# A change to a kernel

A Trainium2 kernel in Tile. Each change is traced through the code before it is run; then its result is given, and at the end why.

## The inputs

From the reference program:

~~~python
kernel_name = 'mk_adaln_ffn_d1_seqx_r4_5d9a81'
~~~

The reference program's inputs, by name, type and shape:

~~~text
x: float32 [32, 256, 256]
fside_BxSxS_0: float32 [32, 256, 256]
itok_B_18_1004: int32 [32]
L0_cond_Wq: float32 [256, 256]
L0_cond_bq: float32 [256]
L0_cond_Wk: float32 [256, 256]
L0_cond_bk: float32 [256]
L0_cond_Wv: float32 [256, 256]
L0_cond_bv: float32 [256]
L0_cond_Wo: float32 [256, 256]
L0_cond_bo: float32 [256]
L0_cond_b_prev: float32 [1, 1, 256]
L0_cond_b_self: float32 [1, 1, 256]
L0_ffn_wqkv: float32 [2, 256, 1536]
L0_ffn_q_scale: float32 [2, 64]
L0_ffn_k_scale: float32 [2, 64]
L0_ffn_wo: float32 [2, 512, 256]
L0_ffn_ln_g: float32 [2, 256]
L0_ffn_ln_b: float32 [2, 256]
L0_ffn_w1: float32 [2, 256, 1364]
L0_ffn_b1: float32 [2, 1364]
L0_ffn_w2: float32 [2, 682, 256]
L0_ffn_b2: float32 [2, 256]
~~~

## The kernel

This version passes the check below.

~~~python
from contextlib import ExitStack
import re
from heapq import heappop, heappush
import numpy as np
import concourse.bass as bass
import concourse.tile as tile
from concourse import mybir
from concourse._compat import with_exitstack
F32 = mybir.dt.float32
BF16 = mybir.dt.bfloat16
I32 = mybir.dt.int32
AF = mybir.ActivationFunctionType
ALU = mybir.AluOpType
AX = mybir.AxisListType
PSUM = bass.MemoryType.PSUM
P = 128
S = 256
D = 256
G = 2
T = G * S
NT = T // P
CH, CD = 16, 16
FH, FD = 8, 64
INNER = FH * FD
HID = int(D * 4 * 2 / 3)
NJ = (HID + P - 1) // P
DEPTH = 2
WINDOW = 128
QK_SCALE = 8.0
BIG = 2.0**100
C_ID = 0
C_MASK = C_ID + P
C_SEL = C_MASK + 3 * P
C_ONE = C_SEL + 8
C_IOTA = C_ONE + 2
C_COLS = C_IOTA + S
def shape_constants():
    misc = np.zeros((P, C_COLS), np.float32)
    misc[:, C_ID : C_ID + P] = np.eye(P, dtype=np.float32)
    q, k = np.arange(P)[:, None], np.arange(P)[None, :]
    own = np.where(k > q, -BIG, 0.0)
    before = np.where(q > k, -BIG, 0.0)
    misc[:, C_MASK : C_MASK + 3 * P] = np.concatenate([own, before, own], 1)
    misc[:, C_IOTA : C_IOTA + S] = np.arange(S, dtype=np.float32)
    p = np.arange(P)
    misc[:, C_ONE] = np.where(p % 32 == CD, 1.0, 0.0)
    misc[:, C_ONE + 1] = np.where(p % 32 == CD + 1, 1.0, 0.0)
    for i in range(8):
        misc[CD * i : CD * i + CD, C_SEL + i] = 1.0
    half = np.arange(0, FD, 2, dtype=np.float32)
    inv = (1.0 / np.float32(10000.0) ** (half / np.float32(FD))).astype(np.float32)
    t = np.arange(S, dtype=np.float32)
    freqs = t[:, None] * inv[None, :]
    freqs = np.concatenate([freqs, freqs], 1)
    base = ((half + np.float32(0.4 * FD)) / np.float32(1.4 * FD)).astype(np.float32)
    power = (t - S // 2) / np.float32(WINDOW // 2)
    scale = base[None, :] ** power[:, None]
    scale = np.concatenate([scale, scale], 1)
    cos, sin = np.cos(freqs), np.sin(freqs)
    sin = np.concatenate([-sin[:, : FD // 2], sin[:, FD // 2 :]], 1)
    rope = np.stack(
        [cos * scale * QK_SCALE, sin * scale * QK_SCALE, cos / scale, sin / scale], 1
    )
    return misc, np.ascontiguousarray(rope.astype(np.float32))
class Tile:
    def __init__(self, name, shape, pool=None, real=None):
        self.name, self.shape, self.pool, self.real = name, tuple(shape), pool, real
        self.log, self.nodes, self.left = [], set(), 0
class View:
    def __init__(self, tile_, shape, box, axes, steps=()):
        self.tile, self.shape, self.box, self.axes, self.steps = tile_, shape, box, axes, steps
    def __getitem__(self, index):
        index = index if isinstance(index, tuple) else (index,)
        box, axes, shape = list(self.box), self.axes and [], []
        for n, size in enumerate(self.shape):
            i = index[n] if n < len(index) else slice(None)
            whole = isinstance(i, slice)
            lo, hi, step = i.indices(size) if whole else (i, i + 1, 1)
            if whole:
                shape.append(len(range(lo, hi, step)))
            if self.axes:
                a = self.axes[n]
                b0, _, bs = box[a]
                box[a] = (b0 + lo * bs, b0 + (hi - 1) * bs + 1, bs * step)
                if whole:
                    axes.append(a)
        return View(self.tile, tuple(shape), tuple(box), axes, (*self.steps, ("__getitem__", (index,), {})))
    def rearrange(self, pattern, **sizes):
        left, right = (
            [g.split() for g in re.findall(r"\(([^)]*)\)|(\S+)", side) for g in [g[0] or g[1]]]
            for side in pattern.split("->")
        )
        for group, size in zip(left, self.shape):
            rest = size
            for name in group:
                rest //= sizes.get(name, 1)
            for name in group:
                sizes.setdefault(name, rest)
        shape = tuple(int(np.prod([sizes[name] for name in g])) for g in right)
        given = {k: v for k, v in sizes.items() if any(k in g and len(g) > 1 for g in left)}
        return View(self.tile, shape, self.box, None, (*self.steps, ("rearrange", (pattern,), given)))
    def unsqueeze(self, n):
        shape = (*self.shape[:n], 1, *self.shape[n:])
        return View(self.tile, shape, self.box, None, (*self.steps, ("unsqueeze", (n,), {})))
    def to_broadcast(self, shape):
        return View(
            self.tile, tuple(shape), self.box, None, (*self.steps, ("to_broadcast", (list(shape),), {}))
        )
    def get(self):
        ap = self.tile.real
        for name, args, kw in self.steps:
            ap = getattr(ap, name)(*args, **kw)
        return ap
def meet(a, b):
    return all(
        p[0] < q[1] and q[0] < p[1] and not (p[2] == q[2] > 1 and (p[0] - q[0]) % p[2])
        for p, q in zip(a, b)
    )
def inside(a, b):
    return all(q[2] == 1 and q[0] <= p[0] and p[1] <= q[1] for p, q in zip(a, b))
class Node:
    def __init__(self, engine, unit, number):
        self.engine, self.unit, self.number = engine, unit or self, number
        self.ops, self.cost, self.table = [], 0.0, None
        self.after, self.then, self.ready, self.tiles = set(), [], 0.0, set()
class Plan:
    HOP = {"PE": 0.22, "V": 0.13, "S": 0.13, "G": 0.15, "D": 0.05}
    def __init__(self, tc, engines, pools, make):
        self.tc, self.engines, self.pools, self.make = tc, engines, pools, make
        self.nodes, self.units, self.unit_, self.group, self.place = [], [], None, 0, 0.0
        self.stage, self.stages, self.done = 0, {}, set()
    def tile(self, pool, name, shape):
        return self.view(Tile(name, shape, pool))
    def kept(self, real, shape):
        return self.view(Tile(None, shape, None, real))
    def view(self, t):
        return View(t, t.shape, tuple((0, n, 1) for n in t.shape), list(range(len(t.shape))))
    def node(self, engine, unit):
        n = Node(engine, unit, len(self.nodes))
        self.nodes.append(n)
        return n
    def unit(self, kind="full", streams=1, after=()):
        u = self.unit_ = self.node("PE", None)
        u.kind, u.streams, u.group, u.feeds, u.takes = kind, streams, self.group, {}, {}
        u.place, u.weight, u.stage = self.place, 0.0, self.stage
        self.stages.setdefault(self.stage, []).append(u)
        for other in after:
            self.edge(other, u)
        self.units.append(u)
        return u
    def edge(self, a, b):
        if a is not b and a not in b.after:
            b.after.add(a)
            a.then.append(b)
    def touch(self, node, v, writes):
        t = v.tile
        for box, other, wrote in t.log:
            if other is not node and (writes or wrote) and meet(box, v.box):
                self.edge(other, node)
                if other.unit.stage != node.unit.stage or (
                    not node.unit.ops and other.unit is not node.unit
                ):
                    self.edge(other, node.unit)
        if writes:
            t.log = [e for e in t.log if not inside(e[0], v.box)]
        t.log.append((v.box, node, writes))
        if t.pool:
            if not t.nodes:
                node.unit.takes[t.pool] = node.unit.takes.get(t.pool, 0) + 1
            t.nodes.add(node)
            node.tiles.add(t)
    def record(self, engine, name, args, kw):
        u = self.unit_
        values = [*args, *kw.values()]
        views = [v for v in values if isinstance(v, View)]
        out = kw.get("out", args[0] if args else None)
        outs = [v for v in (out, kw.get("accum_out")) if isinstance(v, View)]
        size = max([int(np.prod(v.shape[1:])) for v in views], default=1)
        if engine == "PE":
            node, wide = u, int(np.prod(out.shape[1:]))
            cost = (2 if name == "transpose" else 4) * wide / 2400 / u.streams
            cost = max(cost, 0.2) if wide < 64 else cost
            u.weight += cost * (1.0 if u.streams == 1 or u.kind == "cols" else 1.0 / u.streams)
            u.place += cost
            self.place += cost
        else:
            node = self.node(engine, u)
            cost, node.table = self.price(engine, name, args, kw, size)
            self.edge(u, node)
            u.feeds[engine] = u.feeds.get(engine, 0.0) + cost
        node.cost += cost
        node.ops.append((name, args, kw))
        for v in views:
            if not any(v is o for o in outs):
                self.touch(node, v, False)
        for v in outs:
            self.touch(node, v, True)
        return node
    def price(self, engine, name, args, kw, size):
        if engine in "VX":
            extra = {"scalar_tensor_tensor": 0.07, "tensor_tensor_reduce": 0.02}.get(name, 0.0)
            return 0.065 + extra + size / 960, "any" if engine == "X" else None
        if engine == "S":
            func = args[2] if name == "activation" else None
            table = "exp" if func is AF.Exp else "gelu" if func is AF.Gelu else "any"
            return 0.11 + size / 1400 + 0.1 * ("accum_out" in kw) + 0.1 * (table == "gelu"), table
        if engine == "G":
            power = any(v is ALU.pow for v in args)
            return (0.35 + 0.158 * size if power else 0.1 + 0.00215 * size), None
        return 0.06, None
    REST = {"D": 2.2}
    def run(self, policy):
        now, order = {e: 0.0 for e in "VSGD"}, []
        waiting = {e: [] for e in "VSGD"}
        room = dict(self.pools)
        freed, wakes = [], []
        units, self.backlog = [], {e: 0.0 for e in "VSGDX"}
        left = {n: len(n.after) for n in self.nodes}
        self.kind, self.table, pe, blocked = "full", "any", 0.0, 0.0
        self.begin()
        self.tick, self.filled, self.warm = 0, 0.0, False
        for n in self.nodes:
            for t in n.tiles:
                t.left = len(t.nodes)
        self.idle = self.switches = self.cold = 0.0
        def put(n):
            if n.engine == "PE":
                units.append(n)
                return
            if n.engine == "X":
                self.backlog["X"] -= n.cost
                n.engine = min("VS", key=lambda e: max(now[e], n.ready) + sum(m.cost for m in waiting[e]))
                self.backlog[n.engine] += n.cost
            waiting[n.engine].append(n)
        def ended(n, end):
            for m in n.then:
                left[m] -= 1
                m.ready = max(m.ready, end + (0.0 if m.engine == n.engine else self.HOP[n.engine]))
                if not left[m]:
                    put(m)
            heappush(wakes, end + self.HOP[n.engine])
            for t in n.tiles:
                t.left -= 1
                if not t.left:
                    heappush(freed, (end + self.HOP[n.engine], t.pool))
        for n in self.nodes:
            if not left[n]:
                put(n)
        todo = len(self.nodes)
        while todo:
            starts = [
                (max(now[e], min(n.ready for n in waiting[e])), e) for e in "VSGD" if waiting[e]
            ]
            if units:
                starts.append((max(pe, blocked, min(u.ready for u in units)), "PE"))
            if not starts:
                raise RuntimeError("the plan is stuck")
            t, e = min(starts)
            while freed and freed[0][0] <= t:
                p = heappop(freed)[1]
                room[p] += 1
                self.coming[p] -= 1
            if e != "PE":
                ready = [n for n in waiting[e] if n.ready <= t]
                n = min(ready, key=lambda n: self.rank(n, e))
                waiting[e].remove(n)
                cost = n.cost
                if e == "S" and n.table not in ("any", self.table):
                    self.table, cost = n.table, cost + 1.28
                now[e] = t + cost
                self.backlog[e] -= n.cost
                order.append(n)
                todo -= 1
                ended(n, t + cost + self.REST.get(e, 0.0))
                continue
            ready = [
                u for u in units
                if u.ready <= t and all(room[p] >= k for p, k in u.takes.items())
            ]
            self.time, self.room = t, room
            u = policy(self, ready) if ready else None
            if u is None:
                while wakes and wakes[0] <= t:
                    heappop(wakes)
                later = [u.ready for u in units if u.ready > t] + wakes[:1] + [f[0] for f in freed[:1]]
                later += [s for s, x in starts if x != "PE" and s >= t]
                if not later:
                    raise RuntimeError(f"no unit can start: {room} {[u.takes for u in units[:5]]}")
                blocked = max(min(later), t + 1e-6)
                continue
            units.remove(u)
            for p, k in u.takes.items():
                room[p] -= k
            self.idle += t - pe if pe and u.cost else 0.0
            pe = self.stream(u, t)
            for x, k in u.feeds.items():
                self.backlog[x] += k
            self.started(u)
            order.append(u)
            todo -= 1
            ended(u, pe)
        self.finish = pe
        return order
    def begin(self):
        for u in self.units:
            u.gives = {}
        for t in {t for n in self.nodes for t in n.tiles}:
            last = max((n.unit for n in t.nodes), key=lambda u: u.number)
            last.gives[t.pool] = last.gives.get(t.pool, 0) + 1
        self.left = {s: list(units) for s, units in self.stages.items()}
        self.demands, self.active, self.coming = {}, [], dict.fromkeys(self.pools, 0)
    def demand(self, units):
        need, net = {}, {}
        for u in units:
            for p, k in u.takes.items():
                net[p] = net.get(p, 0) - k
                need[p] = max(need.get(p, 0), -net[p])
            for p, k in u.gives.items():
                net[p] = net.get(p, 0) + k
        return need, net
    def started(self, u):
        s = u.stage
        self.left[s].remove(u)
        for p, k in u.gives.items():
            self.coming[p] += k
        if s not in self.active:
            self.active.append(s)
            self.active.sort()
        if self.left[s]:
            self.demands[s] = self.demand(self.left[s])
        else:
            self.active.remove(s)
            del self.left[s]
    def safe(self, u):
        room = {p: k + self.coming[p] for p, k in self.room.items()}
        room["bank"] = self.pools["bank"]
        for p, k in u.takes.items():
            room[p] -= k
        for p, k in u.gives.items():
            room[p] += k
        todo = [(s, self.demands[s]) for s in self.active if s != u.stage]
        todo.append((u.stage, self.demand([o for o in self.left[u.stage] if o is not u])))
        todo.sort(key=lambda item: item[0])
        while todo:
            seen = set()
            for item in todo:
                s, (need, net) = item
                if s[0] not in seen and all(room[p] >= k for p, k in need.items() if p != "bank"):
                    break
                seen.add(s[0])
            else:
                return False
            todo.remove(item)
            for p, k in net.items():
                room[p] += k
        return True
    TICK, FULL = 10.24 / 3, 1.275
    def stream(self, u, t):
        if u.kind != self.kind and u.cost:
            self.switches += 1
            t += 0.1 if "cols" in (u.kind, self.kind) and u.kind != "full" else 0.2
            self.kind = u.kind
        if not u.cost:
            return t
        work, share = u.cost, u.weight / u.cost
        while work > 1e-9:
            n = int(t / self.TICK)
            if n != self.tick:
                self.warm = n == self.tick + 1 and self.filled >= self.FULL
                self.tick, self.filled = n, 0.0
            speed = 1.0 if self.warm else 0.5
            part = min(work, ((n + 1) * self.TICK - t) * speed + 1e-6)
            self.filled += part * share
            self.cold += part / speed - part
            t += part / speed
            work -= part
        return t
    def rank(self, n, e):
        return n.ready + (2.0 if e == "S" and n.table not in ("any", self.table) else 0.0)
    def issue(self, order):
        def real(v):
            if not isinstance(v, View):
                return v
            if v.tile.real is None:
                v.tile.real = self.make(v.tile.pool, v.tile.name, v.tile.shape)
            return v.get()
        for n in order:
            for name, args, kw in n.ops:
                if n.engine in "VS" and name == "copy":
                    name = "tensor_copy" if n.engine == "V" else "copy"
                ins = getattr(self.engines[n.engine], name)(
                    *[real(v) for v in args], **{k: real(v) for k, v in kw.items()}
                )
                self.tc.keep_in_program_order(ins)
class Engine:
    def __init__(self, plan, name):
        self.plan, self.name = plan, name
    def __getattr__(self, method):
        return lambda *args, **kw: self.plan.record(self.name, method, args, kw)
T2, T4, E3, SM = 12, 13, 8, 24
@with_exitstack
def tile_kernel(ctx: ExitStack, tc: tile.TileContext, a: dict, out: bass.AP):
    nc = tc.nc
    x, f = a["x"], a["fside_BxSxS_0"]
    B = x.shape[0]
    NG = B // G
    const = ctx.enter_context(tc.tile_pool(name="const", bufs=1))
    ps = ctx.enter_context(tc.tile_pool(name="ps", bufs=1, space=PSUM))
    pools = {"t2": T2, "t4": T4, "e3": E3, "sm": SM, "bank": 8}
    homes = {
        n: ps if n == "bank" else ctx.enter_context(tc.tile_pool(name=n, bufs=k))
        for n, k in pools.items()
    }
    count = iter(range(1 << 30))
    def make(pool, name, shape):
        return homes[pool].tile(
            list(shape), F32, tag=pool, name=f"{name}_{next(count)}", bufs=pools[pool]
        )
    engines = {"PE": nc.tensor, "V": nc.vector, "S": nc.scalar, "G": nc.gpsimd, "D": nc.sync}
    plan = Plan(tc, engines, pools, make)
    pe, vec, act, pool, dma, either = (Engine(plan, n) for n in ("PE", "V", "S", "G", "D", "X"))
    def kept(name, shape, dtype=F32):
        return plan.kept(const.tile(list(shape), dtype, name=name), shape)
    def sb2(name, *shape):
        return plan.tile("t2", name, shape)
    def sb4(name, *shape):
        return plan.tile("t4", name, shape)
    def sb15(name, *shape):
        return plan.tile("e3", name, shape)
    def sm(name, *shape):
        return plan.tile("sm", name, shape)
    def bank(name, *shape):
        return plan.tile("bank", name, shape or (P, 512))
    def ld(dst, src):
        return dma.dma_start(out=dst, in_=src)
    plan.stage = (-1, 0)
    plan.unit()
    misc = kept("misc", (P, C_IOTA))
    ld(misc, a["c_misc"][:, 0:C_IOTA])
    ident = misc[:, C_ID : C_ID + P]
    mask = misc[:, C_MASK : C_MASK + 3 * P]
    sel = misc[:, C_SEL : C_SEL + 8]
    mean_w = kept("mean_w", (P, P))
    vec.memset(mean_w, 1.0 / D)
    minus_half = kept("minus_half", (P, FH))
    vec.memset(minus_half, -0.5)
    loaded = {}
    def load_sequence(n, after=()):
        plan.unit(after=after)
        loaded[n] = [sb2(name, P, 2, D) for name in ("ft", "xt")]
        for dst, src in zip(loaded[n], (f, x)):
            ld(dst, src[n].rearrange("(t p) d -> p t d", p=P))
    load_sequence(0)
    plan.unit()
    def weight(name, src, cols):
        t = kept(name, (P, 2, cols))
        ld(t, src.rearrange("(c p) e -> p c e", p=P))
        return t
    wq, wk, wv = (weight(f"w{n}", a[f"L0_cond_W{n}"], D) for n in "qkv")
    def column(src, name, cols):
        t = kept(name, (P, cols))
        ld(t, src.rearrange("(c p) -> p c", p=P))
        return t
    b_prev = column(a["L0_cond_b_prev"].rearrange("a b d -> (a b d)"), "b_prev", 2)
    b_self = column(a["L0_cond_b_self"].rearrange("a b d -> (a b d)"), "b_self", 2)
    bq = column(a["L0_cond_bq"], "bq", 2)
    bk = column(a["L0_cond_bk"], "bk", 2)
    bv = kept("bv", (P, D))
    ld(bv, a["L0_cond_bv"].partition_broadcast(P))
    lens_i = kept("lens_i", (B, 1), I32)
    ld(lens_i, a["itok_B_18_1004"].rearrange("(b c) -> b c", c=1))
    lens = kept("lens", (B, 1))
    vec.tensor_copy(lens, lens_i)
    iota = sb2("iota", B, S)
    ld(iota, a["c_misc"][0:B, C_IOTA : C_IOTA + S])
    behind = kept("behind", (B, S))
    vec.tensor_scalar(behind, iota, lens, -BIG, ALU.is_ge, ALU.mult)
    qh, kh = kept("qh", (P, G, 4, S)), kept("kh", (P, G, 4, S))
    vh = kept("vh", (P, G, 2, CH, 32))
    for t, col in ((qh, 0), (kh, 1)):
        pool.tensor_copy(
            t.rearrange("p b g t -> p (b g t)"),
            misc[:, C_ONE + col : C_ONE + col + 1].to_broadcast([P, 4 * T]),
        )
    pool.memset(vh, 0.0)
    pool.memset(vh[:, :, :, :, CD : CD + 1], 1.0)
    plan.unit()
    pb = bank("bias", P, 6)
    for n, (w, b) in enumerate(((wq, b_self), (wk, b_self), (wk, b_prev))):
        for j in range(2):
            for c in range(2):
                pe.matmul(
                    pb[:, 2 * n + j : 2 * n + j + 1],
                    lhsT=w[:, c, j * P : (j + 1) * P],
                    rhs=b[:, c : c + 1],
                    start=(c == 0),
                    stop=(c == 1),
                )
    bias_q, bias_ks, bias_kp = (kept(n, (P, 2)) for n in ("bias_q", "bias_ks", "bias_kp"))
    for n, (t, b) in enumerate(((bias_q, bq), (bias_ks, bk), (bias_kp, bk))):
        vec.tensor_tensor(t, pb[:, 2 * n : 2 * n + 2], b, ALU.add)
    stream = [kept(f"stream{i}", (P, 2, G, S + 1)) for i in range(2)]
    for t in stream:
        vec.memset(t[:, :, :, 0:1], 0.0)
    load_sequence(1)
    plan.unit()
    wo = weight("wo", a["L0_cond_Wo"], D)
    bo = column(a["L0_cond_bo"], "bo", 2)
    rope0 = sb2("rope0", P, 2, 4, FD)
    ld(rope0, a["c_rope"].rearrange("(t p) j d -> p t j d", p=P))
    wqkv, wout, w1, w1t, w2, rope, lg, lb, b1, b2 = ([] for _ in range(10))
    full = HID // P
    last = HID - full * P
    for l in range(DEPTH):
        wqkv.append(weight(f"wqkv{l}", a["L0_ffn_wqkv"][l], 3 * INNER))
        r = kept(f"rope{l + 1}", (P, 2, 4, FD))
        h = FD // 2
        for n, name in enumerate(("q_scale", "k_scale")):
            sc = sb2("qks", P, FD)
            ld(sc, a[f"L0_ffn_{name}"][l].partition_broadcast(P))
            for t in range(2):
                vec.tensor_tensor(r[:, t, 2 * n, :], rope0[:, t, 2 * n, :], sc, ALU.mult)
                for to, of in ((slice(0, h), slice(h, FD)), (slice(h, FD), slice(0, h))):
                    vec.tensor_tensor(
                        r[:, t, 2 * n + 1, to], rope0[:, t, 2 * n + 1, to], sc[:, of], ALU.mult
                    )
        rope.append(r)
        t = kept(f"wout{l}", (P, INNER // P, D))
        ld(t, a["L0_ffn_wo"][l].rearrange("(c p) e -> p c e", p=P))
        wout.append(t)
        w1.append(weight(f"w1{l}", a["L0_ffn_w1"][l], 2 * HID))
        lg.append(column(a["L0_ffn_ln_g"][l], f"lg{l}", 2))
        lb.append(column(a["L0_ffn_ln_b"][l], f"lb{l}", 2))
        b2.append(column(a["L0_ffn_b2"][l], f"b2{l}", 2))
        t = kept(f"b1{l}", (P, 2, NJ))
        vec.memset(t, 0.0)
        for i in range(2):
            v = a["L0_ffn_b1"][l, i * HID : (i + 1) * HID]
            ld(t[:, i, 0:full], v[0 : full * P].rearrange("(c p) -> p c", p=P))
            ld(
                t[i * FD : i * FD + last, 0, full : full + 1],
                v[full * P : HID].rearrange("(p c) -> p c", c=1),
            )
        b1.append(t)
        t = kept(f"w1t{l}", (P, 2, P))
        pool.memset(t, 0.0)
        for i in range(2):
            pool.tensor_copy(
                t[:, :, i * FD : i * FD + last], w1[l][:, :, i * HID + full * P : (i + 1) * HID]
            )
        w1t.append(t)
        t = kept(f"w2{l}", (P, NJ, D))
        ld(t[:, 0:full, :], a["L0_ffn_w2"][l, 0 : full * P].rearrange("(c p) e -> p c e", p=P))
        ld(t[0:last, full, :], a["L0_ffn_w2"][l, full * P : HID])
        w2.append(t)
        plan.unit()
        pb = bank("b1", P, 2, NJ)
        chunks = [(i, j, w1[l][:, :, i * HID + j * P :]) for i in range(2) for j in range(full)]
        for i, j, w in chunks + [(0, full, w1t[l])]:
            for c in range(2):
                pe.matmul(
                    pb[:, i, j : j + 1],
                    lhsT=w[:, c, 0:P],
                    rhs=lb[l][:, c : c + 1],
                    start=(c == 0),
                    stop=(c == 1),
                )
        for i in range(2):
            part = b1[l][:, i, 0 : NJ - i]
            vec.tensor_tensor(part, part, pb[:, i, 0 : NJ - i], ALU.add)
    def projected(name, w, j, src):
        plan.unit()
        pm = bank(name, P, S)
        for c in range(2):
            pe.matmul(
                pm,
                lhsT=w[:, c, j * P : (j + 1) * P],
                rhs=src[:, c, :],
                start=(c == 0),
                stop=(c == 1),
            )
        return pm
    def turned_tiles(name, src):
        plan.unit()
        dst, pt = sb2(name, P, 2, S), bank("turn", P, 2, S)
        for c in range(2):
            for t in range(2):
                pe.transpose(
                    pt[:, c, t * P : (t + 1) * P], src[:, t, c * P : (c + 1) * P], ident
                )
        either.copy(dst, pt)
        return dst
    def prepared(n, b):
        ft, xt = loaded.pop(n)
        fT, xT = turned_tiles("fT", ft), turned_tiles("xT", xt)
        for i in range(4):
            r = 32 * i + CD
            ld(
                kh[r : r + 1, b, :, :],
                behind[n : n + 1, :].unsqueeze(1).to_broadcast([1, 4, S]),
            )
        def spread(dst, src):
            for m in range(8):
                r = 32 * (m % 4)
                ld(dst[r : r + CD, b, m // 4 :: 2, :], src[CD * m : CD * m + CD, :, :])
        qc, kc, prod = sb2("qc", P, 2, S), sb2("kc", P, 2, S), sb2("prod", P, 2, S)
        for j in range(2):
            pm = projected("cq", wq, j, fT)
            act.activation(qc[:, j, :], pm, AF.Identity, bias=bias_q[:, j : j + 1])
        spread(qh, qc)
        for j in range(2):
            pm = projected("ck", wk, j, xT)
            act.activation(kc[:, j, :], pm, AF.Identity, bias=bias_kp[:, j : j + 1])
        spread(kh, kc)
        for j in range(2):
            pm = projected("cs", wk, j, fT)
            vec.scalar_tensor_tensor(
                prod[:, j, :], pm, bias_ks[:, j : j + 1], qc[:, j, :], ALU.add, ALU.mult
            )
        vs = sb2("vs", P, 2, D)
        for t in range(2):
            plan.unit()
            pm = bank("vals")
            for i, src in enumerate((xT, fT)):
                for c in range(2):
                    pe.matmul(
                        pm[:, i * D : (i + 1) * D],
                        lhsT=src[:, c, t * P : (t + 1) * P],
                        rhs=wv[:, c, :],
                        start=(c == 0),
                        stop=(c == 1),
                    )
            vec.tensor_tensor(
                vh[:, b, t, :, 0:CD],
                pm[:, 0:D].rearrange("p (h d) -> p h d", h=CH),
                bv.rearrange("p (h d) -> p h d", h=CH),
                ALU.add,
            )
            vec.tensor_tensor(vs[:, t, :], pm[:, D : 2 * D], bv, ALU.add)
        plan.unit()
        pf = bank("self", P, 2, CH)
        for t in range(2):
            for j in range(2):
                pe.matmul(
                    pf[:, t, 8 * j : 8 * j + 8],
                    lhsT=prod[:, j, t * P : (t + 1) * P],
                    rhs=sel,
                    start=True,
                    stop=True,
                )
        nself = sm("nself", P, 2, CH)
        vec.tensor_scalar(nself, pf, -0.25, None, ALU.mult)
        return vs, nself
    def conditioned(b, vs, nself, res):
        mx = sm("mx", P, 2, CH)
        for g in range(4):
            plan.unit("rows", 4)
            sc = [bank("S", P, 2, S) for _ in range(4)]
            for t in range(2):
                for i in range(4):
                    r = 32 * i
                    pe.matmul(
                        sc[i][:, t, :],
                        lhsT=qh[r : r + CD + 1, b, g, t * P : (t + 1) * P],
                        rhs=kh[r : r + CD + 1, b, g, :],
                        start=True,
                        stop=True,
                    )
            for i in range(4):
                vec.tensor_reduce(mx[:, :, 4 * g + i], sc[i], AX.X, ALU.max)
        nm, es = sm("nm", P, 2, CH), sm("es", P, 2, CH)
        vec.scalar_tensor_tensor(nm, mx, -0.25, nself, ALU.mult, ALU.min)
        pool.tensor_tensor(es, nm, nself, ALU.subtract)
        act.activation(es, es, AF.Exp)
        plan.unit()
        pt = bank("nmT", P, 2, P)
        for t in range(2):
            pe.transpose(pt[0:CH, t, :], nm[:, t, :], ident)
        rows = sb2("rows", CH, S)
        act.activation(rows, pt[0:CH].rearrange("h t q -> h (t q)"), AF.Copy, scale=4.0)
        for i in range(4):
            r = 32 * i + CD + 1
            ld(qh[r : r + 1, b, :, :], rows[i::4, :])
        oh = sb4("oh", P, 4, S)
        for g in range(4):
            plan.unit("rows", 4)
            sc = [bank("ST", P, 2, S) for _ in range(4)]
            for k in range(2):
                for i in range(4):
                    r = 32 * i
                    pe.matmul(
                        sc[i][:, k, :],
                        lhsT=kh[r : r + CD + 2, b, g, k * P : (k + 1) * P],
                        rhs=qh[r : r + CD + 2, b, g, :],
                        start=True,
                        stop=True,
                    )
            eT = [sb2("eT", P, 2, S) for _ in range(4)]
            for i in range(4):
                act.activation(eT[i], sc[i], AF.Exp, scale=0.25)
            plan.unit("cols", 4)
            acc = bank("AV", P, S)
            for k in range(2):
                for i in range(4):
                    pe.matmul(
                        acc[32 * i : 32 * i + 32, :],
                        lhsT=vh[:, b, k, 4 * g + i, :],
                        rhs=eT[i][:, k, :],
                        start=(k == 0),
                        stop=(k == 1),
                    )
            either.copy(oh[:, g, :], acc)
        at = sb2("at", P, 2, D)
        for t in range(2):
            plan.unit()
            pt = bank("ohT", P, 4, P)
            for g in range(4):
                pe.transpose(pt[:, g, :], oh[:, g, t * P : (t + 1) * P], ident)
            o = pt.rearrange("p g (i r) -> p (g i) r", r=32)
            den = sm("den", P, CH)
            vec.tensor_tensor(den, o[:, :, CD], es[:, t, :], ALU.add)
            vec.reciprocal(den, den)
            tv = sb2("tv", P, CH, CD)
            pool.tensor_tensor(
                tv,
                vs[:, t, :].rearrange("p (h d) -> p h d", h=CH),
                es[:, t, :].unsqueeze(2).to_broadcast([P, CH, CD]),
                ALU.mult,
            )
            vec.tensor_tensor(tv, tv, o[:, :, 0:CD], ALU.add)
            pool.tensor_tensor(
                at[:, t, :].rearrange("p (h d) -> p h d", h=CH),
                tv,
                den.unsqueeze(2).to_broadcast([P, CH, CD]),
                ALU.mult,
            )
        aT = turned_tiles("aT", at)
        for e in range(2):
            pm = projected("co", wo, e, aT)
            read = plan.unit_
            act.activation(res[:, e, b, 1:], pm, AF.Identity, bias=bo[:, e : e + 1])
        return read
    def attention(l, b, res):
        v, qT, kT = sb4("v", P, 2, FH, FD), sb4("qT", P, 4, S), sb4("kT", P, 4, S)
        rq = sm("rq", P, 2, FH)
        for w in range(2):
            raw, ss = sb4("raw", P, 2, FH, FD), sm("ss", P, 2, FH)
            for j in range(3):
                plan.unit()
                pm = bank("qkv"[j], P, FH, FD)
                for c in range(2):
                    pe.matmul(
                        pm,
                        lhsT=res[:, c, b, 1 - c + w * P : 1 - c + (w + 1) * P],
                        rhs=wqkv[l][:, c, j * INNER : (j + 1) * INNER],
                        start=(c == 0),
                        stop=(c == 1),
                    )
                if j == 2:
                    act.copy(v[:, w], pm)
                    continue
                sq, rot = sb2("sq", P, FH, FD), sb2("rot", P, FH, FD)
                act.activation(sq, pm, AF.Square)
                h = FD // 2
                cos, sin = rope[l][:, w, 2 * j, :], rope[l][:, w, 2 * j + 1, :]
                vec.tensor_tensor(
                    raw[:, j], pm, cos.unsqueeze(1).to_broadcast([P, FH, FD]), ALU.mult
                )
                for to, of in ((slice(0, h), slice(h, FD)), (slice(h, FD), slice(0, h))):
                    vec.tensor_tensor(
                        rot[:, :, to],
                        pm[:, :, of],
                        sin[:, to].unsqueeze(1).to_broadcast([P, FH, h]),
                        ALU.mult,
                    )
                vec.tensor_reduce(ss[:, j, :], sq, AX.X, ALU.add)
                pool.tensor_tensor(raw[:, j], raw[:, j], rot, ALU.add)
                vec.tensor_scalar(ss[:, j, :], ss[:, j, :], 1e-24, None, ALU.max)
                if j:
                    pool.tensor_tensor(ss[:, j, :], ss[:, j, :], minus_half, ALU.pow)
                    pool.tensor_tensor(
                        raw[:, j],
                        raw[:, j],
                        ss[:, j, :].unsqueeze(2).to_broadcast([P, FH, FD]),
                        ALU.mult,
                    )
                else:
                    pool.tensor_tensor(rq[:, w, :], ss[:, 0, :], minus_half, ALU.pow)
            for j, dst in ((0, qT), (1, kT)):
                plan.unit()
                pt = bank("qkT", P, 4, P)
                flat = raw[:, j].rearrange("p h d -> p (h d)")
                for c in range(4):
                    pe.transpose(pt[:, c, :], flat[:, c * P : (c + 1) * P], ident)
                either.copy(dst[:, :, w * P : (w + 1) * P], pt)
        def scores(c):
            plan.unit("rows", 2)
            sc = [bank("sc", P, 3 * P) for _ in range(2)]
            for w in range(2):
                for i in range(2):
                    r = FD * i
                    pe.matmul(
                        sc[i][:, w * P : (2 * w + 1) * P],
                        lhsT=qT[r : r + FD, c, w * P : (w + 1) * P],
                        rhs=kT[r : r + FD, c, 0 : (w + 1) * P],
                        start=True,
                        stop=True,
                    )
            nm, den = sm("nm", P, 2, 2), sm("den", P, 2, 2)
            es = [sb15("ex", P, 3, P) for _ in range(2)]
            flat = [
                [e[:, w : 2 * w + 1, :].rearrange("p k q -> p (k q)") for w in range(2)] for e in es
            ]
            for i in range(2):
                for w in range(2):
                    vec.tensor_tensor_reduce(
                        out=flat[i][w],
                        in0=sc[i][:, w * P : (2 * w + 1) * P],
                        in1=mask[:, w * P : (2 * w + 1) * P],
                        scale=1.0,
                        scalar=-3.0e38,
                        op0=ALU.add,
                        op1=ALU.max,
                        accum_out=nm[:, w, i : i + 1],
                    )
            scale = rq[:, :, 2 * c : 2 * c + 2]
            vec.scalar_tensor_tensor(nm, nm, -1.0, scale, ALU.mult, ALU.mult)
            for i in range(2):
                for w in range(2):
                    act.activation(
                        flat[i][w],
                        flat[i][w],
                        AF.Exp,
                        bias=nm[:, w, i : i + 1],
                        scale=scale[:, w, i : i + 1],
                        accum_out=den[:, i, w : w + 1],
                    )
            vec.reciprocal(den, den)
            for i in range(2):
                for w in range(2):
                    vec.tensor_scalar(
                        flat[i][w], flat[i][w], den[:, i, w : w + 1], None, ALU.mult
                    )
            return es
        def turned(es):
            plan.unit()
            eTs = []
            for e in es:
                pt = bank("exT", P, 3, P)
                for k in range(3):
                    pe.transpose(pt[:, k, :], e[:, k, :], ident)
                eT = sb15("exT", P, 3, P)
                act.copy(eT, pt)
                eTs.append(eT)
            return eTs
        def weighed(c, eTs):
            plan.unit("cols", 2)
            acc = bank("av", P, S)
            for k, w, tile_, start in (
                (slice(0, 2), slice(0, S), 0, True),
                (slice(2, 3), slice(P, S), 1, False),
            ):
                for i in range(2):
                    r = FD * i
                    pe.matmul(
                        acc[r : r + FD, w],
                        lhsT=v[:, tile_, 2 * c + i, :],
                        rhs=eTs[i][:, k, :].rearrange("p k q -> p (k q)"),
                        start=start,
                        stop=not start,
                    )
            either.copy(oT[:, c, :], acc)
        oT = sb4("oT", P, 4, S)
        for c in range(4):
            weighed(c, turned(scores(c)))
        for e in range(2):
            plan.unit()
            pm = bank("wout", P, S)
            for c in range(4):
                pe.matmul(
                    pm,
                    lhsT=wout[l][:, c, e * P : (e + 1) * P],
                    rhs=oT[:, c, :],
                    start=(c == 0),
                    stop=(c == 3),
                )
            vec.tensor_tensor(res[:, e, b, 1:], res[:, e, b, 1:], pm, ALU.add)
    def feedforward(l, res):
        shifted = [res[:, c, :, 1 - c : 1 - c + S] for c in range(2)]
        plan.unit()
        xs, cen, sq = sb2("xs", P, G, S), sb4("cen", P, 2, T), sb4("sq", P, 2, T)
        pool.tensor_tensor(xs, shifted[0], shifted[1], ALU.add)
        plan.unit()
        pm = bank("mean", P, G, S)
        pe.matmul(
            pm.rearrange("p b s -> p (b s)"), lhsT=mean_w, rhs=xs.rearrange("p b s -> p (b s)"),
            start=True, stop=True,
        )
        for c in range(2):
            vec.tensor_tensor(
                cen[:, c, :].rearrange("p (b s) -> p b s", b=G), shifted[c], pm, ALU.subtract
            )
            act.activation(sq[:, c], cen[:, c], AF.Square)
        pool.tensor_tensor(sq[:, 0], sq[:, 0], sq[:, 1], ALU.add)
        plan.unit()
        pv = bank("var", P, NT)
        for t in range(NT):
            pe.matmul(
                pv[:, t : t + 1],
                lhsT=sq[:, 0, t * P : (t + 1) * P],
                rhs=mean_w[:, 0:1],
                start=True,
                stop=True,
            )
        rstd = sm("rstd", P, NT)
        vec.tensor_scalar(rstd, pv, 1e-5, None, ALU.add)
        pool.tensor_tensor(rstd, rstd, minus_half[:, 0:NT], ALU.pow)
        plan.unit()
        pr = bank("rs")
        for t in range(NT):
            pe.transpose(
                pr[:, t * P : (t + 1) * P], rstd[:, t : t + 1].to_broadcast([P, P]), ident
            )
        hl = sb4("hl", P, 2, T)
        for c in range(2):
            vec.scalar_tensor_tensor(
                hl[:, c, :], cen[:, c, :], lg[l][:, c : c + 1], pr, ALU.mult, ALU.mult
            )
        def hidden(w):
            plan.unit()
            pm = bank("w1")
            for c in range(2):
                pe.matmul(pm, lhsT=w[:, c, :], rhs=hl[:, c, :], start=(c == 0), stop=(c == 1))
            return pm
        def gate(pm, bias, m=P):
            t = sb2("act", P, T)
            act.activation(t[:m, :], pm, AF.Gelu, bias=bias)
            return t
        def gated(t, pm, bias, m=P):
            vec.scalar_tensor_tensor(t[:m, :], pm, bias, t[:m, :], ALU.add, ALU.mult)
        for js in (range(0, 3), range(3, full)):
            acts = []
            for j in js:
                e0 = HID + j * P
                acts.append(
                    (P, j, gate(hidden(w1[l][:, :, e0 : e0 + P]), b1[l][:, 1, j : j + 1]))
                )
            if js[-1] == full - 1:
                pm, bias = hidden(w1t[l]), b1[l][:, 0, full : full + 1]
                t = gate(pm[FD : FD + last, :], bias[FD : FD + last, :], last)
                gated(t, pm[0:last, :], bias[0:last, :], last)
                acts.append((last, full, t))
            for m, j, t in acts:
                if m == P:
                    gated(t, hidden(w1[l][:, :, j * P : (j + 1) * P]), b1[l][:, 0, j : j + 1])
            for e in range(2):
                plan.unit()
                y = bank("w2", P, G, S)
                for n, (m, j, t) in enumerate(acts):
                    pe.matmul(
                        y.rearrange("p b s -> p (b s)"),
                        lhsT=w2[l][:m, j, e * P : (e + 1) * P],
                        rhs=t[:m, :],
                        start=(n == 0),
                        stop=(n == len(acts) - 1),
                    )
                part = res[:, e, :, 1:]
                if js[0]:
                    vec.tensor_tensor(part, part, y, ALU.add)
                else:
                    vec.scalar_tensor_tensor(part, y, b2[l][:, e : e + 1], part, ALU.add, ALU.add)
        return plan.unit_
    def finished(n, b, res, after):
        plan.unit(after=after)
        ot, pt = sb2("ot", P, 2, D), bank("out", P, 2, D)
        ld(ot, x[n].rearrange("(t p) d -> p t d", p=P))
        plan.unit()
        for w in range(2):
            for c in range(2):
                pe.transpose(
                    pt[:, w, c * P : (c + 1) * P], res[:, c, b, 1 + w * P : 1 + (w + 1) * P], ident
                )
        vec.tensor_tensor(ot, ot, pt, ALU.add)
        ld(out[n].rearrange("(t p) d -> p t d", p=P), ot)
    gates = []
    for p in range(NG):
        plan.group, plan.place = p, 0.0
        res = stream[p % 2]
        heads, done = [], []
        for b in range(G):
            plan.stage = (p, 1 + b)
            n = G * p + b
            if n > 1:
                load_sequence(n, gates[p - 1][b : b + 1])
            heads.append(prepared(n, b))
        for b in range(G):
            plan.stage = (p, 3 + b)
            done.append(conditioned(b, *heads[b], res))
        gates.append(done)
        for b in range(G):
            plan.stage = (p, 5, b)
            attention(0, b, res)
        plan.stage = (p, 6)
        feedforward(0, res)
        for b in range(G):
            plan.stage = (p, 7, b)
            attention(1, b, res)
        plan.stage = (p, 8)
        late = feedforward(1, res)
        for b in range(G):
            plan.stage = (p, 9 + b)
            finished(G * p + b, b, res, (late,))
    PERIOD = 215.0
    def policy(state, ready):
        def score(u):
            at = u.group * PERIOD + u.place
            s = AGE * at
            if u.kind != state.kind and u.cost:
                s += SWITCH
            for e, k in u.feeds.items():
                s += OVER * max(0.0, state.backlog[e] + k - DEEP)
                if u.cost:
                    s -= FEED * min(k / u.cost, 3.0)
            return s
        first = min(s[0] for s in state.left)
        ready = [u for u in ready if u.group <= max(first, 0) + 2 and state.safe(u)]
        return min(ready, key=score) if ready else None
    AGE, SWITCH, OVER, DEEP, FEED = 0.02, 0.6, 2.0, 3.0, 1.0
    order = plan.run(policy)
    print("plan", plan.finish, "idle", plan.idle, "switches", plan.switches, "cold", plan.cold)
    with nc.allow_non_contiguous_dma(reason="vectors, once"):
        plan.issue(order)
_INS = [
    "x", "fside_BxSxS_0", "itok_B_18_1004",
    "L0_cond_Wq", "L0_cond_bq", "L0_cond_Wk", "L0_cond_bk", "L0_cond_Wv", "L0_cond_bv",
    "L0_cond_Wo", "L0_cond_bo", "L0_cond_b_prev", "L0_cond_b_self",
    "L0_ffn_wqkv", "L0_ffn_q_scale", "L0_ffn_k_scale", "L0_ffn_wo", "L0_ffn_ln_g", "L0_ffn_ln_b",
    "L0_ffn_w1", "L0_ffn_b1", "L0_ffn_w2", "L0_ffn_b2",
]
def kernel(**inputs):
    import concourse.bacc as _bacc
    from concourse.bass_utils import run_bass_kernel_spmd as _run
    nc = _bacc.Bacc("TRN2", target_bir_lowering=False, num_devices=1)
    given = {name: np.ascontiguousarray(inputs[name]) for name in _INS}
    given["c_misc"], given["c_rope"] = shape_constants()
    arrays, args = {}, {}
    for name, v in given.items():
        arrays[f"in_{name}_dram"] = v
        args[name] = nc.dram_tensor(
            f"in_{name}_dram", v.shape, mybir.dt.from_np(v.dtype), kind="ExternalInput"
        ).ap()
    out = nc.dram_tensor("out_0_dram", given["x"].shape, F32, kind="ExternalOutput").ap()
    with tile.TileContext(nc) as tc:
        tile_kernel(tc, args, out)
    r = _run(nc, [arrays], core_ids=[0])
    return r.results[0]["out_0_dram"]
~~~

## The check

Each version is built for the chip and then run in the instruction-level simulator with its race detector on. The run must end, and the outputs must be finite and agree with the reference within bounds. A version can fail by a data race, a semaphore race, a deadlock, NaN or inf, wrong values, a read of memory that it has not written, or a refusal by the build. The simulator fills memory that was never written with NaN and refuses most reads of bytes that still belong to an earlier tile. Tile gives a tile its slot at its first write; tiles of one tag take their slots in the order in which the code first writes them, while other ready work may be reordered; a deadlock over slots is found when the kernel is built. The race detector takes semaphore waits and drains, with what follows from them, as order. Queue order serves between TensorE's matmuls and transposes, except in the row-tile case below; on another engine it does not order a compute instruction's write after an earlier compute instruction's read, whatever the distance. It also counts as data races, when nothing orders them, two engines on one PSUM bank and 32-partition quadrant, reads included; two matmuls from different row tiles of one tiling mode into one bank and quadrant; and two Pool instructions in which different Q7 cores both read or both write the same 16 partitions, the cores being counted from each operand's start partition. A wait on an engine's compute instruction covers its earlier compute instructions. Most reads of SBUF or PSUM bytes last written under another tensor's name are refused, padding included.

## Change 1, to the kernel above

~~~diff
--- before.py
+++ after.py
@@ -1025,9 +1025,9 @@
         first = min(s[0] for s in state.left)
         ready = [u for u in ready if u.group <= max(first, 0) + 2 and state.safe(u)]
         return min(ready, key=score) if ready else None
-    AGE, SWITCH, OVER, DEEP, FEED = 0.02, 0.6, 2.0, 3.0, 1.0
+    AGE, SWITCH, OVER, DEEP, FEED = 0.02, 0.6, 2.0, 3.0, 2.0
     order = plan.run(policy)
-    print("plan", plan.finish, "idle", plan.idle, "switches", plan.switches, "cold", plan.cold)
+    print('plan',round(plan.finish),round(plan.idle),plan.switches,round(plan.cold))
     with nc.allow_non_contiguous_dma(reason="vectors, once"):
         plan.issue(order)
 _INS = [
~~~

### Trace

1. The diff has one hunk with two lines.
- `FEED` goes from 1.0 to 2.0. It is read only in `score(u)` inside `policy`. It changes the order that `plan.run` returns, and so the issue order on every engine, the order in which `make` creates tiles in the tags `t2`, `t4`, `e3`, `sm` and `bank`, and the slots and PSUM banks they get. No instruction, shape, index or operand changes.
- The `print` now rounds three floats. It runs on the host and touches no buffer.

2. The print. `plan.finish`, `plan.idle` and `plan.cold` are Python floats set in `run` and `stream`, so `round` is defined on them.

3. What the weight can choose. The term is `s -= FEED * min(k / u.cost, 3.0)` per fed engine, so its largest bonus moves from 3 to 6 per engine. The choice is among `ready` units only. A node enters `units` or `waiting` through `put` only when `left[m]` is 0, so any order keeps every recorded edge.

4. Do the edges cover every hazard? `touch` adds an edge when `(writes or wrote) and meet(box, v.box)`. A write drops only log entries `inside` its box, and it has just taken edges from them.
- The shifted read in `attention` for c=1, w=0 is `res[:, 1, b, 0:128]`. It meets the memset of column 0 and the write of `res[:, e, b, 1:]`.
- `rearrange`, `unsqueeze` and `to_broadcast` keep the whole box with `axes` None, which is conservative.
- The strided write `dst[r:r+CD, b, m // 4 :: 2, :]` for m=0 has box (0,4,2) on the group axis and for m=4 has (1,4,2). `meet` separates them, as the data are disjoint. The reader `qh[.., g, ..]` has step 1 and meets the writer.
- `accum_out` is logged as a write through `outs`.
- `lens` and the bias views are arguments, so they are logged as reads.
Program semantics therefore hold in any order that respects the edges.

5. Untracked memory. Raw DRAM operands are not Views. Inputs are only read, and `out[n]` is written once per n from `ot`. There is no DRAM scratch, so no hidden order is lost.

6. Reuse of `qh`, `kh`, `vh` across groups. `prepared(n=2, b=0)` rewrites `kh[16:17, 0]`, which group 0 reads in `conditioned`. The log holds those reads, so the write follows them. The stale row `CD + 1` of `qh` is not read by the first scores, which stop at `r + CD + 1`.

7. PSUM accumulation. All matmuls of a unit sit in `u.ops` and issue back to back, so the pairs `start=(c == 0)`, `stop=(c == 1)` never interleave with another unit. The Trainium skill, PSUM — Partial Sum Buffer, warns that a second first matmul clears the bits of the whole bank on the quadrants it writes. In `vals` the group i=0 ends before i=1 starts, inside one unit. Row-tiled units use one bank per row tile: `sc = [bank(...) for _ in range(4)]`. These facts do not depend on `FEED`.

8. Can a new order ask for more slots than exist? A unit starts only if `room[p] >= k`, and `room` is returned only when `t.left` reaches 0, after the last node of the tile is already in `order`. `takes` is charged at unit start, while a consumer node that first writes a tile is issued later through `self.edge(u, node)`. Live tiles in issue order thus stay within 12, 13, 8, 24 and 8. One oddity: in `finished`, the bank `pt` is first touched by the second unit, which is the one charged. Slot waits always point back to nodes earlier in the issued order, given slots taken from a free pool.

9. Can the planner itself stall with `RuntimeError("no unit can start")`? `safe` is a banker's test over active stages for the SBUF pools. It sets `room["bank"]` to full and skips banks, so banks need a separate look. A bank's readers are nodes of the same unit. Their other inputs from earlier units are tied to the unit by a stage difference. For a consumer recorded after the matmuls in the same stage, such as `prod` reading `qc`, only the node gets the edge, so the `cs` bank can wait on a `cq` unit that itself needs a bank. A larger `FEED` favours `cs` units, two per sequence. The `gates` hold back later loads, so at most a few such banks are held. Likewise `gated` units hold banks while earlier units are pending, and a four-bank `rows` unit needs 4 of 8. A stall is possible in principle but cannot be shown without the timed run; held banks whose producers need one bank each drain once any bank frees.

10. Weighing. Data order is closed by steps 3 to 7, and Tile derives the semaphores from the issued order. The riskiest effect is the new slot order, closed by `all(room[p] >= k for p, k in u.takes.items())` with `state.safe(u)`. The remaining risk is a planner stall or slot deadlock at build. The forecast is a pass.

Verdict before the run: it passes the check (chance of passing: 88 in 100).

### Result

The version deadlocked.

~~~text
DeadlockException: Deadlock detected!
Tile act_2540_9630 (needed by I-9631, InstActivation from kernel.py::391) is waiting for a slot of tag 't2' of pool 't2' (bufs=12); all of that tag's slots are held by act_2518_9562, act_2521_9574, act_2529_9601, eT_2535_9619, eT_2537_9624, eT_2538_9626, eT_2539_9628, fT_2502_9510, kc_2505_9520, qc_2510_9535, vs_2478_9412, xT_2501_9504.
If the tiles on a line above must be live at the same time, raise bufs= for their tag or give some of them another tag.
  line 1053, in kernel: with tile.TileContext(nc) as tc:
~~~

## Trying a fix

`act_2540` needs a thirteenth `t2` slot in the issued order; the twelve holders are three `act`, four `eT`, and `fT`, `kc`, `qc`, `vs`, `xT`. Step 8 missed that `touch` charges a tile only to the first recorded unit. `qc[:, 0, :]` and `qc[:, 1, :]` do not meet, so the j=1 unit has no edge from j=0 and takes nothing. With `room["t2"]` at 0, j=0 is refused while j=1 may start and write the tile uncharged. The new `FEED` order likely did this with `kc` or `qc`. One repair is to start the charged unit first. An edge in `touch` also covers `prod`, `vs`, `at`, `oh`, `mx`, `raw`, `ss`, `rq`, `v`, `qT`, `kT` and `oT`, and keeps `FEED`.

~~~diff
--- before.py
+++ after.py
@@ -168,4 +168,6 @@
             if not t.nodes:
                 node.unit.takes[t.pool] = node.unit.takes.get(t.pool, 0) + 1
+                t.home = node.unit
+            self.edge(t.home, node.unit)
             t.nodes.add(node)
             node.tiles.add(t)
~~~

Every node that touches a pooled tile now follows the unit charged for it, and a slot returns only after the tile's last node, so live `t2` tiles in issue order stay within 12. The edges run from earlier to later recorded units, so they close no cycle. They narrow the choice of units; a planner stall over banks, or another order with a fault of its own, remains possible. A pass is likely. Chance of passing: 85 in 100.

The patched version passed the check.

The pass confirms that ordering every touching unit after the charged unit cures the deadlock with `FEED` at 2.0; the patched version was not run on a chip. The run does not show which tile went uncounted. In the try, "takes nothing" holds for `t2` only: the j=1 unit still takes a bank. Nor must `t2` be full for j=1 to start first: its unit also feeds `D` with the loads of `spread`, so the `FEED` term can put it before j=0. The edge gives up some freedom: a second unit waits even when slots are free. `safe` still leaves banks out of its test, so another order could still stall the planner there.

## Why change 1 failed

The rule that decides the case is in the code and the check: `takes` is charged under `if not t.nodes:` to the unit recorded first, while Tile gives the slot at the first write issued. The count is sure to hold only if the charged unit starts before the first write of the tile is issued. The passing kernel has the same hole; only its order under `FEED` 1.0 protected it.

On a chip. The build stops while the instructions are being ordered, so no program exists and nothing reaches a chip.

The trace in hindsight. Step 8 went wrong: "Live tiles in issue order thus stay within 12, 13, 8, 24 and 8." It assumed that the unit charged in `takes` also starts before any other unit that writes the tile. The one place that it examined for this was `pt` in `finished`. Step 4 had already noted that `meet` separates disjoint writes, without carrying that over to the count.

Step 10 repeats the error: the `room[p] >= k` test and `state.safe(u)` both rest on `takes`, so neither closes it. The last sentence of step 8, that slot waits always point back to earlier nodes, falls with the count.

Step 1 was also too strong in "No instruction, shape, index or operand changes." `put` picks the engine of each `either.copy` from the planned times, and `issue` then emits `tensor_copy` or `copy`, so a new order can change those instructions. That has no part in this deadlock.

Step 9's planner stall did not occur here: the exception comes from the `tile.TileContext` line, not from the planner.

To carry over. When a change can alter the order planned by a scheduler inside the kernel that counts slots itself, list the pooled tiles written by more than one unit and check that the unit charged for the slot always starts before any write of the tile is issued.
